# A change to a kernel

A Trainium2 kernel in raw Bass. Each change is traced through the code before it is run; then its result is given, and at the end why.

## The inputs

From the reference program:

~~~python
kernel_name = 'mk_decoder_postln_d1_seqx_r8_a3f4e9'
~~~

The reference program's inputs, by name, type and shape:

~~~text
x: float32 [4, 256, 256]
ctx_2048: float32 [4, 256, 256]
L0_attn_Wq1: float32 [256, 128]
L0_attn_Wq2: float32 [128, 512]
L0_attn_Wk1: float32 [256, 128]
L0_attn_Wk2: float32 [128, 512]
L0_attn_Wv: float32 [256, 512]
L0_attn_Wo: float32 [512, 256]
L0_attn_norm_w: float32 [512]
L0_ffn_w_gate: float32 [1024, 256]
L0_ffn_w_up: float32 [1024, 256]
L0_ffn_w_down: float32 [256, 1024]
~~~

## The kernel

This version passes the check below. Parts that the changes do not touch are left out, as marked.

~~~python
from contextlib import ExitStack
import concourse.bass as bass
from concourse import mybir
F32 = mybir.dt.float32
F32R = mybir.dt.float32r
ALU = mybir.AluOpType
ACT = mybir.ActivationFunctionType
AX_X = mybir.AxisListType.X
P = 128
B = 4
T = 256
TT = T // P
E = 256
EC = E // P
HD = 128
C = 512
CC = C // P
H = 8
D = T // H
Q = P // D
HP = H // 2
F = 1024
FC = F // P
FP = FC // 2
# ... lines 25 to 93 stand in the diff
    for name, starts in PLAN.items():
        if name.split(".")[0] == engine:
# ... lines 96 to 102 stand in the diff
            return stack.enter_context(nc.sbuf_tensor(name, shape, dt))
        def sem(name):
            return stack.enter_context(nc.semaphore(name))
        def halves(name, shape):
            return sb(name + "_hi", shape, F32R), sb(name + "_lo", shape, F32R)
        w_low = halves("w_low", [P, 2, EC, HD])
        w_high = halves("w_high", [P, 2, C])
        w_v = halves("w_v", [P, EC, C])
        w_o = halves("w_o", [P, CC, E])
# ... lines 112 to 123 stand in the diff
        dec = sb("dec", [P, CC, T])
        hid = sb("hid", [P, CC, T])
        gat = sb("gat", [P, CC, T])
        o = halves("o", [P, CC, T])
# ... lines 128 to 147 stand in the diff
        ms = sb("ms", [P, TT])
        rms = sb("rms", [P, TT])
        bn = sb("bn", [P, 3, TT, 6])
        mv = sb("mv", [P, 3, TT, 2])
        ve = sb("ve", [P, 3, TT])
# ... lines 153 to 161 stand in the diff
        high_w_hi, high_w_lo = sem("high_w_hi"), sem("high_w_lo")
        v_w_hi, v_w_lo = sem("v_w_hi"), sem("v_w_lo")
        o_scaled, o_w_hi, o_w_lo = sem("o_scaled"), sem("o_w_hi"), sem("o_w_lo")
        ffn_w_hi, ffn_w_lo = sem("ffn_w_hi"), sem("ffn_w_lo")
        xt_hi, xt_lo = sem("xt_hi"), sem("xt_lo")
        consts, const_v = sem("consts"), sem("const_v")
        low_done, low_hi, low_lo = sem("low_done"), sem("low_hi"), sem("low_lo")
        value_done, decay_done, query_done = sem("value_done"), sem("decay_done"), sem("query_done")
        tan1, tan2, dec_done, kv_done = sem("tan1"), sem("tan2"), sem("dec_done"), sem("kv_done")
        state_done, qtan, silu_done, out_done = sem("state_done"), sem("qtan"), sem("silu_done"), sem("out_done")
        sq_done, o_hi, o_lo = sem("sq_done"), sem("o_hi"), sem("o_lo")
        squares_done, sq_turned, ms_done, rms_done = sem("squares_done"), sem("sq_turned"), sem("ms_done"), sem("rms_done")
        mixed_done = sem("mixed_done")
        added = [sem(f"added{n}") for n in range(3)]
        bn_done = [sem(f"bn_done{n}") for n in range(3)]
        mv_done = [sem(f"mv_done{n}") for n in range(3)]
        ve_done = [sem(f"ve_done{n}") for n in range(3)]
        rstd_done = [sem(f"rstd_done{n}") for n in range(3)]
        normed = [sem(f"normed{n}") for n in range(3)]
# ... lines 181 to 197 stand in the diff
            held = [None] * len(ring)
            n = 0
# ... lines 200 to 204 left out
                    n += 1
        def wait_freed(pe, step):
# ... lines 207 to 221 stand in the diff
                    sp.wait_ge(x1_lo, b - 1)
                sp.dma_start(res_i[:, b % 2, :, :].rearrange("p t e -> p (t e)"), x[b]).then_inc(in_x[b % 2], 16)
# ... lines 224 to 227 left out
            def stack_rows(dst, parts, b, done):
                for n, src in enumerate(parts):
                    to = dst[n * D:(n + 1) * D, :, :].rearrange("p (j t) e -> p j (t e)", j=Q)
                    sp.dma_start(to.bitcast(F32), src[:, :, :].rearrange("p t e -> p (t e)").bitcast(F32)).then_inc(done, 16)
            def stack_ctx(b):
# ... lines 233 to 245 stand in the diff
                sp.dma_start(x1_dram[b], res_i[:, b % 2, :, :].rearrange("p t e -> p (t e)")).then_inc(x_out, 16)
# ... lines 247 to 279 stand in the diff
                elif (kind, b) != ("xt", 0):
                    do[kind](b)
            sp.wait_ge(stored, 16 * B)
        @block.tensor
        def _(pe):
            def product(dst, weights, moving, terms, last=None):
                n = 0
                for term in terms:
                    for wn, xn in ((0, 0), (0, 1), (1, 0)):
                        ins = nc.tensor.matmul(dst, weights[wn](term), moving[xn](term),
                                               start=(n == 0), stop=(n == 3 * len(terms) - 1))
                        n += 1
                return ins
# ... lines 293 to 341 left out
            def scores(b, i):
                ps = place["scores", b, i]
                pe.wait_ge(ctx_stacked, stacks * (b + 1))
                pe.wait_ge(x_stacked, stacks * (b + 1))
                for h in range(2):
                    for c in range(EC):
# ... lines 348 to 385 stand in the diff
                ps = place["turn_x", b, i]
                pe.wait_ge(normed[1], b + 1)
                for c in range(EC):
                    for t in range(TT):
                        ins = nc.tensor.transpose(ps[:, c * T + t * P:c * T + (t + 1) * P],
                                                  res[:, b, t, c * P:(c + 1) * P], ident[:, :])
                ins.then_inc(x_turned, 1)
# ... lines 393 to 399 stand in the diff
                    for k in range(2):
                        first = (2 * i + k) * P
                        ins = product(ps[:, 2 * n + k, :], [lambda c, h=h: w[h][:, c, first:first + P] for h in (0, 1)],
                                      [lambda c, h=h: x2t[h][:, c, :] for h in (0, 1)], range(EC))
                ins.then_inc(hidden_done, 1)
# ... lines 405 to 417 stand in the diff
                wait_freed(pe, (kind, b, i))
# ... lines 419 to 436 stand in the diff
                    act.wait_ge(x_stacked, stacks * b)
                nc.scalar.activation(x1_h[0][:, :, :], res_i[:, b % 2, :, :], ACT.Copy).then_inc(x1_hi, 1)
            def low_high(b, i):
                ps = place["low", b, 0]
# ... lines 441 to 466 left out
            def outputs(b, i):
                act.wait_ge(out_done, b + 1)
                act.wait_ge(kv_done, b + 1)
                act.wait_ge(dec_done, b + 1)
                nc.scalar.activation(tan[:, :, :], dec[:, :, :], ACT.Square).then_inc(sq_done, 1)
# ... lines 472 to 491 stand in the diff
                    act.wait_ge(hidden_done, FP * b)
                nc.scalar.activation(x2t[0][:, :, :], place["turn_x", b, 0][:, :].rearrange("p (c t) -> p c t", c=EC),
                                     ACT.Copy).then_inc(x2_hi, 1)
            def gate(b, i):
# ... lines 496 to 500 left out
                nc.scalar.activation(gu[:, n % 2, :].rearrange("p (k t) -> p k t", k=2),
                                     place["hidden", b, i][:, 0:2, :], ACT.Tanh, scale=0.5).then_inc(gtan, 1)
            def g_high(b, i):
# ... lines 504 to 540 stand in the diff
                nc.vector.tensor_tensor(low[1][:, :, :], ps[:, :].rearrange("p (w t) -> p w t", w=2), low[0][:, :, :],
                                        ALU.subtract).then_inc(low_lo, 1)
            def recur(b, i):
# ... lines 544 to 547 left out
                nc.vector.scalar_tensor_tensor(out=hid[:, :, :], in0=tan[:, :, :], scalar=1.0, in1=place["value", b, 0][:, :, :],
                                               op0=ALU.subtract, op1=ALU.mult).then_inc(kv_done, 1)
# ... lines 550 to 556 left out
                nc.vector.scalar_tensor_tensor(out=gat[:, :, :], in0=gat[:, :, :], scalar=1.0, in1=place["query", b, 0][:, :, :],
                                               op0=ALU.add, op1=ALU.mult).then_inc(silu_done, 1)
# ... lines 559 to 570 left out
            def norm_stats(n, b, tile):
                if b >= 1:
                    dve.wait_ge(mv_done[n], TT * b)
                for t in range(TT):
                    nc.vector.bn_stats(bn[:, n, t, :], tile[:, t, :]).then_inc(bn_done[n], 1)
                if b >= 1:
                    dve.wait_ge(normed[n], b)
                for t in range(TT):
                    dve.wait_ge(bn_done[n], TT * b + t + 1)
                    nc.vector.bn_aggr(mv[:, n, t, :], bn[:, n, t, :]).then_inc(mv_done[n], 1)
# ... lines 581 to 592 left out
                    ins = nc.vector.scalar_tensor_tensor(out=x_i[:, t, :], in0=place["mixed", b, 0][:, t * E:(t + 1) * E],
                                                         scalar=rms[:, t:t + 1], in1=x_i[:, t, :],
                                                         op0=ALU.mult, op1=ALU.add)
# ... lines 596 to 598 left out
            def norm1(b, i):
                x_i = res_i[:, b % 2, :, :]
                norm_apply(0, b, x_i)
            def x1_rest(b, i):
# ... lines 603 to 637 stand in the diff
                dve.wait_ge(x_moved[b], 16)
                nc.vector.tensor_tensor(res[:, b, :, :], res[:, b, :, :], inv_b[:, :, :], ALU.add).then_inc(added[1], 1)
                dve.wait_ge(added[1], b + 1)
                norm_stats(1, b, res[:, b, :, :])
            def norm2(b, i):
# ... lines 643 to 645 left out
                nc.vector.tensor_tensor(x2t[1][:, :, :], place["turn_x", b, 0][:, :].rearrange("p (c t) -> p c t", c=EC),
                                        x2t[0][:, :, :], ALU.subtract).then_inc(x2_lo, 1)
            def gate(b, i):
                n = FP * b + i
                ps = place["hidden", b, i]
                v = gu[:, n % 2, :].rearrange("p (k t) -> p k t", k=2)
                dve.wait_ge(gtan, n + 1)
                nc.vector.scalar_tensor_tensor(out=v, in0=v, scalar=1.0, in1=ps[:, 0:2, :], op0=ALU.add,
                                               op1=ALU.mult).then_inc(gate_done, 1)
# ... lines 655 to 671 stand in the diff
        @block.gpsimd
        def _(pool):
            nc.gpsimd.memset(ident[:, :], 0.0).then_inc(consts, 1)
            nc.gpsimd.memset(power[:, :], -0.5).then_inc(consts, 1)
# ... lines 676 to 688 stand in the diff
                pool.wait_ge(in_ctx, 16 * (b + 1))
                if b >= 1:
                    pool.wait_ge(ctx_stacked, stacks * b)
                same(ctx_h[0][:, :, :], ctx_raw[:, :, :]).then_inc(ctx_hi, 1)
                pool.wait_ge(ctx_hi, b + 1)
                nc.gpsimd.tensor_tensor(ctx_h[1][:, :, :], ctx_raw[:, :, :], ctx_h[0][:, :, :], ALU.subtract).then_inc(ctx_lo, 1)
# ... lines 695 to 715 stand in the diff
                    pool.wait_ge(mixed_done, b)
                nc.gpsimd.tensor_tensor(o[1][:, :, :], dec[:, :, :], o[0][:, :, :], ALU.subtract).then_inc(o_lo, 1)
            def inv_root(out, var, factor, eps, ve_, done_ve, done, b):
# ... lines 719 to 731 left out
            def g_rest(b, i):
                n = FP * b + i
# ... lines 734 to 743 stand in the diff
           L0_attn_norm_w, L0_ffn_w_gate, L0_ffn_w_up, L0_ffn_w_down):
# ... lines 745 to 749 left out
    def channels(z):
        return z.transpose(0, 2, 1).reshape(B, EC, P, T).transpose(0, 2, 1, 3).reshape(B, P, EC * T)
# ... lines 752 to 754 left out
    wq1, wk1, wq2, wk2, wv, wo, norm_w, gate, up, down = (np.asarray(w) for w in (
        L0_attn_Wq1, L0_attn_Wk1, L0_attn_Wq2, L0_attn_Wk2, L0_attn_Wv, L0_attn_Wo, L0_attn_norm_w,
        L0_ffn_w_gate, L0_ffn_w_up, L0_ffn_w_down))
    arrays = {
# ... lines 759 to 765 stand in the diff
        "wo": rows(wo),
        "norm": norm_w.reshape(CC, P).T,
        "w_ffn": np.concatenate([rows(gate.T), rows(up.T), rows(down.T)], axis=1).reshape(P, 6, 1024),
# ... lines 769 to 777 left out
~~~

## The check

Each version is built for the chip and then run in the instruction-level simulator with its race detector on. The run must end, and the outputs must be finite and agree with the reference within bounds. A version can fail by a data race, a semaphore race, a deadlock, NaN or inf, wrong values, a read of memory that it has not written, or a refusal by the build. The simulator fills memory that was never written with NaN and refuses most reads of bytes that still belong to an earlier tile. The race detector takes semaphore waits and drains, with what follows from them, as order. Queue order serves between TensorE's matmuls and transposes, except in the row-tile case below; on another engine it does not order a compute instruction's write after an earlier compute instruction's read, whatever the distance. It also counts as data races, when nothing orders them, two engines on one PSUM bank and 32-partition quadrant, reads included; two matmuls from different row tiles of one tiling mode into one bank and quadrant; and two Pool instructions in which different Q7 cores both read or both write the same 16 partitions, the cores being counted from each operand's start partition. A wait on an engine's compute instruction covers its earlier compute instructions. Most reads of SBUF or PSUM bytes last written under another tensor's name are refused, padding included.

## Change 1, to the kernel above

~~~diff
--- before.py
+++ after.py
@@ -25,69 +25,68 @@
 RMS_EPS = 1e-6
 LN_EPS = 1e-5
 STACK = 3 * D
-ROWS = STACK + 2
 ATT_SCALE = float(D) ** -0.5
 PLAN = {
-    "pe.low": [[0.0], [11.0], [22.0], [34.0]],
-    "pe.decay": [[1.6], [12.6], [23.6], [35.6]],
-    "pe.value": [[3.2], [14.2], [25.2], [37.2]],
-    "pe.query": [[5.9], [16.9], [27.9], [39.9]],
-    "pe.squares": [[14.0], [25.0], [36.0], [48.0]],
-    "pe.mixed": [[15.0], [26.0], [37.0], [49.0]],
-    "pe.scores": [[23.0, 24.0, 25.0, 26.0], [36.0, 37.0, 38.0, 39.0], [49.0, 50.0, 51.0, 52.0], [65.0, 66.0, 67.0, 68.0]],
-    "pe.turn_max": [[28.0], [41.0], [54.0], [70.0]],
-    "pe.shifted": [[32.0, 33.0, 34.0, 35.0], [45.0, 46.0, 47.0, 48.0], [58.0, 59.0, 60.0, 61.0], [74.0, 75.0, 76.0, 77.0]],
-    "pe.sums": [[37.0], [50.0], [63.0], [79.0]],
-    "pe.context": [[38.0], [51.0], [64.0], [80.0]],
-    "pe.turn_x": [[43.0], [56.0], [69.0], [85.0]],
-    "pe.hidden": [[46.0, 49.0, 52.0, 55.0], [62.0, 65.0, 68.0, 71.0], [80.0, 83.0, 86.0, 89.0], [100.0, 103.0, 106.0, 109.0]],
-    "pe.down": [[59.0, 61.6], [75.0, 77.6], [93.0, 95.6], [113.0, 115.6]],
-    "act.xt": [[-0.2], [10.8], [21.8], [33.8]],
-    "act.low": [[1.4], [12.4], [23.4], [35.4]],
-    "act.decay": [[3.0], [14.0], [25.0], [37.0]],
-    "act.query": [[6.8], [17.8], [28.8], [40.8]],
-    "act.outputs": [[11.0], [22.0], [33.0], [45.0]],
-    "act.x1": [[20.0], [31.0], [42.0], [54.0]],
-    "act.negate": [[29.0], [42.0], [55.0], [71.0]],
-    "act.exp": [[33.0, 34.0, 35.0, 36.0], [46.0, 47.0, 48.0, 49.0], [59.0, 60.0, 61.0, 62.0], [75.0, 76.0, 77.0, 78.0]],
-    "act.x2": [[44.0], [57.0], [70.0], [86.0]],
-    "act.gate": [[49.0, 52.0, 55.0, 58.0], [65.0, 68.0, 71.0, 74.0], [83.0, 86.0, 89.0, 92.0], [103.0, 106.0, 109.0, 112.0]],
-    "act.g": [[51.0, 54.0, 57.0, 60.0], [67.0, 70.0, 73.0, 76.0], [85.0, 88.0, 91.0, 94.0], [105.0, 108.0, 111.0, 114.0]],
-    "dve.xt": [[0.0], [11.0], [22.0], [34.0]],
-    "dve.low": [[1.7], [12.7], [23.7], [35.7]],
-    "dve.recur": [[6.0], [17.0], [28.0], [40.0]],
-    "dve.silu": [[7.0], [18.0], [29.0], [41.0]],
-    "dve.squares": [[14.5], [25.5], [36.5], [48.5]],
-    "dve.mixed": [[17.5], [28.5], [39.5], [51.5]],
-    "dve.norm1": [[19.0], [30.0], [41.0], [53.0]],
-    "dve.x1": [[20.1], [31.1], [42.1], [54.1]],
-    "dve.max": [[24.0, 25.0, 26.0, 27.0], [37.0, 38.0, 39.0, 40.0], [50.0, 51.0, 52.0, 53.0], [66.0, 67.0, 68.0, 69.0]],
-    "dve.negate": [[29.1], [42.1], [55.1], [71.1]],
-    "dve.spread": [[38.0], [51.0], [64.0], [80.0]],
-    "dve.weigh": [[40.0], [53.0], [66.0], [82.0]],
-    "dve.norm2": [[42.0], [55.0], [68.0], [84.0]],
-    "dve.x2": [[44.1], [57.1], [70.1], [86.1]],
-    "dve.gate": [[49.5, 52.5, 55.5, 58.5], [65.5, 68.5, 71.5, 74.5], [83.5, 86.5, 89.5, 92.5], [103.5, 106.5, 109.5, 112.5]],
-    "dve.down": [[62.0, 64.6], [78.0, 80.6], [96.0, 98.6], [116.0, 118.6]],
-    "dve.norm3": [[66.5], [82.5], [100.5], [120.5]],
-    "pool.outputs": [[9.0], [20.0], [31.0], [43.0]],
-    "pool.rms": [[14.8], [25.8], [36.8], [48.8]],
-    "pool.norm1": [[18.0], [29.0], [40.0], [52.0]],
-    "pool.ctx": [[3.0], [30.0], [42.0], [60.0]],
-    "pool.norm2": [[41.0], [54.0], [67.0], [83.0]],
-    "pool.g": [[51.5, 54.5, 57.5, 60.5], [67.5, 70.5, 73.5, 76.5], [85.5, 88.5, 91.5, 94.5], [105.5, 108.5, 111.5, 114.5]],
-    "pool.norm3": [[66.0], [82.0], [100.0], [120.0]],
-    "pool.weights": [[10.0, 13.0, 16.0, 19.0, 22.0, 25.0]],
-    "sp.xt": [[-1.0], [1.0], [20.0], [30.0]],
-    "sp.ctx": [[2.0], [26.0], [39.0], [56.0]],
-    "sp.x": [[1.5], [10.0], [30.0], [42.0]],
-    "sp.weights": [[6.0, 8.0, 10.0, 12.0, 14.0, 16.0]],
-    "sp.ctx_t": [[12.0]],
-    "sp.stack_ctx": [[8.0], [37.0], [54.0], [75.0]],
-    "sp.stack_x": [[20.5], [38.0], [55.0], [76.0]],
-    "sp.move_x": [[21.0], [32.0], [43.0], [55.0]],
-    "sp.stack_max": [[31.0], [44.0], [60.0], [83.0]],
-    "sp.store": [[80.0], [96.0], [111.0], [130.0]],
+    "pe.low": [[0.0], [60.0], [120.0], [180.0]],
+    "pe.decay": [[1.0], [61.0], [121.0], [181.0]],
+    "pe.value": [[2.0], [62.0], [122.0], [182.0]],
+    "pe.query": [[3.0], [63.0], [123.0], [183.0]],
+    "pe.squares": [[8.0], [68.0], [128.0], [188.0]],
+    "pe.mixed": [[9.0], [69.0], [129.0], [189.0]],
+    "pe.scores": [[12, 13, 14, 15], [72, 73, 74, 75], [132, 133, 134, 135], [192, 193, 194, 195]],
+    "pe.turn_exp": [[12.7, 13.7, 14.7, 15.7], [72.7, 73.7, 74.7, 75.7], [132.7, 133.7, 134.7, 135.7], [192.7, 193.7, 194.7, 195.7]],
+    "pe.inverse": [[20.5], [80.5], [140.5], [200.5]],
+    "pe.context": [[21.0], [81.0], [141.0], [201.0]],
+    "pe.turn_x": [[25.0], [85.0], [145.0], [205.0]],
+    "pe.hidden": [[30.0, 31.5, 33.0, 34.5], [90.0, 91.5, 93.0, 94.5], [150.0, 151.5, 153.0, 154.5], [210.0, 211.5, 213.0, 214.5]],
+    "pe.down": [[40.0], [100.0], [160.0], [220.0]],
+    "act.xt": [[0.0], [60.0], [120.0], [180.0]],
+    "act.low": [[0.0], [60.0], [120.0], [180.0]],
+    "act.decay": [[1.0], [61.0], [121.0], [181.0]],
+    "act.query": [[3.0], [63.0], [123.0], [183.0]],
+    "act.outputs": [[6.0], [66.0], [126.0], [186.0]],
+    "act.weights": [[12.0, 12.1, 12.2, 12.3, 12.4, 12.5]],
+    "act.x1": [[11.0], [71.0], [131.0], [191.0]],
+    "act.exp": [[12.6, 13.6, 14.6, 15.6], [72.6, 73.6, 74.6, 75.6], [132.6, 133.6, 134.6, 135.6], [192.6, 193.6, 194.6, 195.6]],
+    "act.turned": [[12.8, 13.8, 14.8, 15.8], [72.8, 73.8, 74.8, 75.8], [132.8, 133.8, 134.8, 135.8], [192.8, 193.8, 194.8, 195.8]],
+    "act.inverse": [[20.5], [80.5], [140.5], [200.5]],
+    "act.x2": [[26.0], [86.0], [146.0], [206.0]],
+    "act.gate": [[31.0, 32.5, 34.0, 35.5], [91.0, 92.5, 94.0, 95.5], [151.0, 152.5, 154.0, 155.5], [211.0, 212.5, 214.0, 215.5]],
+    "act.g": [[32.0, 33.5, 35.0, 36.5], [92.0, 93.5, 95.0, 96.5], [152.0, 153.5, 155.0, 156.5], [212.0, 213.5, 215.0, 216.5]],
+    "dve.xt": [[0.0], [60.0], [120.0], [180.0]],
+    "dve.low": [[0.0], [60.0], [120.0], [180.0]],
+    "dve.recur": [[4.0], [64.0], [124.0], [184.0]],
+    "dve.silu": [[5.0], [65.0], [125.0], [185.0]],
+    "dve.squares": [[8.0], [68.0], [128.0], [188.0]],
+    "dve.mixed": [[9.0], [69.0], [129.0], [189.0]],
+    "dve.norm1": [[10.0], [70.0], [130.0], [190.0]],
+    "dve.x1": [[11.0], [71.0], [131.0], [191.0]],
+    "dve.max": [[12.4, 13.4, 14.4, 15.4], [72.4, 73.4, 74.4, 75.4], [132.4, 133.4, 134.4, 135.4], [192.4, 193.4, 194.4, 195.4]],
+    "dve.invert": [[20.0], [80.0], [140.0], [200.0]],
+    "dve.weigh": [[22.0], [82.0], [142.0], [202.0]],
+    "dve.norm2": [[23.0], [83.0], [143.0], [203.0]],
+    "dve.x2": [[26.0], [86.0], [146.0], [206.0]],
+    "dve.gate": [[31.0, 32.5, 34.0, 35.5], [91.0, 92.5, 94.0, 95.5], [151.0, 152.5, 154.0, 155.5], [211.0, 212.5, 214.0, 215.5]],
+    "dve.down": [[40.0], [100.0], [160.0], [220.0]],
+    "dve.norm3": [[45.0], [105.0], [165.0], [225.0]],
+    "pool.wo": [[-1.0]],
+    "pool.outputs": [[6.0], [66.0], [126.0], [186.0]],
+    "pool.rms": [[8.5], [68.5], [128.5], [188.5]],
+    "pool.norm1": [[10.0], [70.0], [130.0], [190.0]],
+    "pool.ctx": [[9.0], [69.0], [129.0], [189.0]],
+    "pool.norm2": [[23.0], [83.0], [143.0], [203.0]],
+    "pool.g": [[32.0, 33.5, 35.0, 36.5], [92.0, 93.5, 95.0, 96.5], [152.0, 153.5, 155.0, 156.5], [212.0, 213.5, 215.0, 216.5]],
+    "pool.norm3": [[45.0], [105.0], [165.0], [225.0]],
+    "pool.weights": [[12.0, 12.1, 12.2, 12.3, 12.4, 12.5, 12.6, 12.7, 12.8, 12.9, 13.0, 13.1]],
+    "sp.xt": [[0.0], [60.0], [120.0], [180.0]],
+    "sp.ctx": [[1.0], [13], [73], [133]],
+    "sp.x": [[5.0], [65.0], [125.0], [185.0]],
+    "sp.weights": [[0.5, 0.6, 0.7, 0.8, 0.9, 1.0]],
+    "sp.ctx_t": [[1.2], [20.0], [80.0], [140.0]],
+    "sp.stack_ctx": [[9.0], [69.0], [129.0], [189.0]],
+    "sp.stack_x": [[11.0], [71.0], [131.0], [191.0]],
+    "sp.move_x": [[14.0], [74.0], [134.0], [194.0]],
+    "sp.store": [[50.0], [110.0], [170.0], [230.0]],
 }
 def in_order(engine):
     out = []
@@ -96,7 +95,7 @@
             out += [(start, len(out), name.split(".")[1], b, i)
                     for b, parts in enumerate(starts) for i, start in enumerate(parts)]
     return [(name, b, i) for _, _, name, b, i in sorted(out)]
-PAIR_KINDS = ("value", "decay", "query", "scores", "shifted", "hidden")
+PAIR_KINDS = ("value", "decay", "query", "scores", "turn_exp", "hidden", "down")
 def decoder_layer(nc, xT, x, ctx, ctxT, w1, w2, wv, wo, norm, w_ffn, out, x1_dram):
     with ExitStack() as stack:
         def sb(name, shape, dt=F32):
@@ -112,12 +111,10 @@
         w_gate = halves("w_gate", [P, EC, F])
         w_up = halves("w_up", [P, EC, F])
         w_down = halves("w_down", [P, FC, E])
-        prob = sb("prob", [P, H, EC, E])
-        raw = prob[:, :, :, :].rearrange("p (s h) c e -> p s (h c e)", s=4)
         normw = sb("normw", [P, CC])
         res_i = sb("res_i", [P, 2, TT, E])
         res = sb("res", [P, B, TT, E])
-        xt_raw = sb("xt_raw", [P, 2, EC, T])
+        xt_raw = res[:, :, :, :].rearrange("p b t e -> p b (t e)")
         xt = halves("xt", [P, 2, EC, T])
         low = halves("low", [P, 2, T])
         tan = sb("tan", [P, CC, T])
@@ -128,20 +125,24 @@
         ctx_raw = sb("ctx_raw", [P, TT, E])
         ctx_h = halves("ctx_h", [P, TT, E])
         x1_h = halves("x1_h", [P, TT, E])
-        ctx_t = sb("ctx_t", [P, B, EC, T])
+        ctx_t = sb("ctx_t", [P, 2, EC, T])
         c_stack = sb("c_stack", [P, H, E], F32R)
         x_stack = sb("x_stack", [P, H, E], F32R)
         top = sb("top", [P, H, EC])
-        neg = halves("neg", [2 * H, P])
-        sum_t = sb("sum_t", [P, E // 32, 32])
-        inv = sb("inv", [P, TT, E // 32])
+        shift = sb("shift", [P, H, EC])
+        numer = sb("numer", [P, 2, 4, E])
+        prob = sb("prob", [P, H, EC, E])
+        total = sb("total", [P, H, EC])
+        inv_wide = sb("inv_wide", [P, TT, EC, Q, D])
+        raw = [prob[:, 2 * s:2 * s + 2, :, :].rearrange("p h c e -> p (h c e)") for s in range(4)]
+        raw += [numer[:, s, :, :].rearrange("p h e -> p (h e)") for s in range(2)]
+        ffn_raw = [raw[s] for s in (4, 5, 0, 1, 2, 3)]
         inv_b = sb("inv_b", [P, TT, E])
         x2t = halves("x2t", [P, EC, T])
         gu = sb("gu", [P, 2, 2 * T])
         g = halves("g", [P, FC, T])
         ident = sb("ident", [P, P])
         ones = sb("ones", [P, D])
-        pick = sb("pick", [P, TT, D])
         quarter = sb("quarter", [P, 1])
         power = sb("power", [P, TT])
         sq_t = sb("sq_t", [P, TT, 32])
@@ -153,9 +154,9 @@
         rstd = sb("rstd", [P, 3, TT])
         pair = [stack.enter_context(nc.psum_tensor(f"pair{i}", [P, 4, 256], F32)) for i in range(3)]
         single = [stack.enter_context(nc.psum_tensor(f"single{i}", [P, 512], F32)) for i in range(2)]
-        in_xt = [sem("in_xt0"), sem("in_xt1")]
+        in_xt = [sem(f"in_xt{b}") for b in range(B)]
         in_x = [sem("in_x0"), sem("in_x1")]
-        in_ctx, in_ctxt = sem("in_ctx"), sem("in_ctxt")
+        in_ctx, in_ctxt = sem("in_ctx"), [sem("in_ctxt0"), sem("in_ctxt1")]
         in_low, in_high, in_v, in_o, in_norm = (sem(n) for n in ("in_low", "in_high", "in_v", "in_o", "in_norm"))
         in_ffn = [sem(f"in_ffn{c}") for c in range(6)]
         low_w_hi, low_w_lo = sem("low_w_hi"), sem("low_w_lo")
@@ -181,17 +182,16 @@
         ctx_hi, ctx_lo, ctx_stacked = sem("ctx_hi"), sem("ctx_lo"), sem("ctx_stacked")
         x1_hi, x1_lo, x_stacked, x_moved = sem("x1_hi"), sem("x1_lo"), sem("x_stacked"), [sem(f"x_moved{b}") for b in range(B)]
         x_out = sem("x_out")
-        scores_done, top_done, top_turned = sem("scores_done"), sem("top_done"), sem("top_turned")
-        neg_hi, neg_lo, neg_stacked = sem("neg_hi"), sem("neg_lo"), sem("neg_stacked")
-        shifted_done, exp_done, sums_done, context_done = sem("shifted_done"), sem("exp_done"), sem("sums_done"), sem("context_done")
-        sum_turned, inv_done, inv_spread, weighed = sem("sum_turned"), sem("inv_done"), sem("inv_spread"), sem("weighed")
+        scores_done, top_done, shift_done, exp_done = sem("scores_done"), sem("top_done"), sem("shift_done"), sem("exp_done")
+        exp_turned, prob_done, context_done = sem("exp_turned"), sem("prob_done"), sem("context_done")
+        inv_done, inv_turned, inv_spread, weighed = sem("inv_done"), sem("inv_turned"), sem("inv_spread"), sem("weighed")
         x_turned, x2_hi, x2_lo = sem("x_turned"), sem("x2_hi"), sem("x2_lo")
         hidden_done, gtan, gate_done, g_done = sem("hidden_done"), sem("gtan"), sem("gate_done"), sem("g_done")
         g_hi, g_lo, down_done = sem("g_hi"), sem("g_lo"), sem("down_done")
         stored = sem("stored")
-        freed_by = {"value": kv_done, "decay": tan1, "query": silu_done, "scores": top_done,
-                    "shifted": exp_done, "hidden": g_done, "low": low_lo, "squares": sq_turned,
-                    "mixed": added[0], "turn_max": neg_lo, "sums": sum_turned, "context": weighed,
+        freed_by = {"value": kv_done, "decay": tan1, "query": silu_done, "scores": exp_done,
+                    "turn_exp": prob_done, "hidden": g_done, "low": low_lo, "squares": sq_turned,
+                    "mixed": added[0], "inverse": inv_spread, "context": weighed,
                     "turn_x": x2_lo, "down": added[2]}
         place, before = {}, {}
         for ring, kinds in ((pair, True), (single, False)):
@@ -207,15 +207,19 @@
             if before[step] is not None:
                 kind, b, i = before[step]
                 pe.wait_ge(freed_by[kind], len(PLAN["pe." + kind][b]) * b + i + 1)
+        def ffn_chunk(c, first, end):
+            w = (w_gate, w_gate, w_up, w_up, w_down, w_down)[c]
+            k = c % 2
+            if c < 4:
+                return [x[:, k, first * E:end * E] for x in w]
+            return [x[:, 4 * k + first:4 * k + end, :].rearrange("p k n -> p (k n)") for x in w]
         stacks = 16 * 3
         block = stack.enter_context(nc.Block())
         @block.sync
         def _(sp):
             out_v = out.rearrange("b (t p) e -> b p t e", p=P)
             def load_xt(b):
-                if b >= 2:
-                    sp.wait_ge(xt_lo, b - 1)
-                sp.dma_start(xt_raw[:, b % 2, :, :].rearrange("p c t -> p (c t)"), xT[b]).then_inc(in_xt[b % 2], 16)
+                sp.dma_start(xt_raw[:, b, :], xT[b]).then_inc(in_xt[b], 16)
             def load_x(b):
                 if b >= 2:
                     sp.wait_ge(x_out, 16 * (b - 1))
@@ -233,13 +237,13 @@
                 sp.wait_ge(ctx_hi, b + 1)
                 sp.wait_ge(ctx_lo, b + 1)
                 if b >= 1:
-                    sp.wait_ge(shifted_done, HP * b)
+                    sp.wait_ge(scores_done, HP * b)
                 stack_rows(c_stack, (ctx_h[0], ctx_h[1], ctx_h[0]), b, ctx_stacked)
             def stack_x(b):
                 sp.wait_ge(x1_hi, b + 1)
                 sp.wait_ge(x1_lo, b + 1)
                 if b >= 1:
-                    sp.wait_ge(shifted_done, HP * b)
+                    sp.wait_ge(scores_done, HP * b)
                 stack_rows(x_stack, (x1_h[0], x1_h[0], x1_h[1]), b, x_stacked)
             def move_x(b):
                 sp.wait_ge(normed[0], b + 1)
@@ -247,33 +251,25 @@
                 sp.wait_ge(x_out, 16 * (b + 1))
                 sp.dma_start(res[:, b, :, :].rearrange("p t e -> p (t e)"),
                              x1_dram[b].rearrange("(d j) e -> j d e", j=Q)).then_inc(x_moved[b], 16)
-            def stack_max(b):
-                for n, ready in ((0, neg_hi), (1, neg_lo)):
-                    sp.wait_ge(ready, b + 1)
-                    if b >= 1 and n == 0:
-                        sp.wait_ge(shifted_done, HP * b)
-                    row = x_stack[STACK + n:STACK + n + 1, :, :].rearrange("p h (c m) -> p (h c) m", c=EC)
-                    sp.dma_start(row.bitcast(F32), neg[n][:, :].bitcast(F32)).then_inc(neg_stacked, 16)
             def load_ffn(c):
-                slot = c % 4
-                if c < 4:
-                    sp.wait_ge([low_w_lo, high_w_lo, v_w_lo, o_w_lo][c], 1)
-                else:
-                    sp.wait_ge(ffn_w_lo, c - 3)
-                sp.dma_start(raw[:, slot, :], w_ffn[:, c, :]).then_inc(in_ffn[c], 16)
+                if c >= 2:
+                    sp.wait_ge([low_w_lo, high_w_lo, v_w_lo, o_w_lo][c - 2], 1)
+                sp.dma_start(ffn_raw[c], w_ffn[:, c, :]).then_inc(in_ffn[c], 16)
             def store(b):
                 sp.wait_ge(normed[2], b + 1)
                 sp.dma_start(out_v[b], res[:, b, :, :]).then_inc(stored, 16)
             def load_ctx_t(b):
-                sp.dma_start(ctx_t[:, :, :, :].rearrange("p b c t -> p (b c t)"), ctxT).then_inc(in_ctxt, 16)
-            sp.dma_start(raw[:, 0, 0:2 * EC * HD], w1).then_inc(in_low, 16)
+                if b >= 2:
+                    sp.wait_ge(context_done, b - 1)
+                sp.dma_start(ctx_t[:, b % 2, :, :].rearrange("p c t -> p (c t)"), ctxT[b]).then_inc(in_ctxt[b % 2], 16)
+            sp.dma_start(raw[0][:, 0:2 * EC * HD], w1).then_inc(in_low, 16)
             load_xt(0)
-            sp.dma_start(raw[:, 1, :], w2).then_inc(in_high, 16)
-            sp.dma_start(raw[:, 2, :], wv).then_inc(in_v, 16)
+            sp.dma_start(raw[1], w2).then_inc(in_high, 16)
+            sp.dma_start(raw[2], wv).then_inc(in_v, 16)
             sp.dma_start(normw[:, :], norm).then_inc(in_norm, 16)
-            sp.dma_start(raw[:, 3, :], wo).then_inc(in_o, 16)
+            sp.dma_start(raw[3], wo).then_inc(in_o, 16)
             do = {"xt": load_xt, "x": load_x, "ctx": load_ctx, "ctx_t": load_ctx_t, "stack_ctx": stack_ctx,
-                  "stack_x": stack_x, "move_x": move_x, "stack_max": stack_max, "store": store}
+                  "stack_x": stack_x, "move_x": move_x, "store": store}
             for kind, b, i in in_order("sp"):
                 if kind == "weights":
                     load_ffn(i)
@@ -348,38 +344,35 @@
                         ins = nc.tensor.matmul(ps[:, 2 * h + c, :], x_stack[0:STACK, 2 * i + h, c * P:(c + 1) * P],
                                                c_stack[0:STACK, 2 * i + h, :], start=True, stop=True)
                 ins.then_inc(scores_done, 1)
-            def turn_max(b, i):
-                ps = place["turn_max", b, i]
-                pe.wait_ge(consts, 7)
-                pe.wait_ge(top_done, HP * (b + 1))
-                nc.tensor.transpose(ps[0:2 * H, 0:P], top[:, :, :].rearrange("p h c -> p (h c)"), ident[:, :]).then_inc(top_turned, 1)
-            def shifted(b, i):
-                ps = place["shifted", b, i]
-                pe.wait_ge(neg_stacked, 32 * (b + 1))
+            def turn_exp(b, i):
+                ps = place["turn_exp", b, i]
+                n = HP * b + i
+                pe.wait_ge(consts, 3)
+                pe.wait_ge(exp_done, n + 1)
                 for h in range(2):
+                    for k in range(EC):
+                        for c in range(EC):
+                            ins = nc.tensor.transpose(ps[:, 2 * h + k, c * P:(c + 1) * P],
+                                                      numer[:, n % 2, 2 * h + c, k * P:(k + 1) * P], ident[:, :])
+                ins.then_inc(exp_turned, 1)
+            def inverse(b, i):
+                ps = place["inverse", b, i]
+                pe.wait_ge(inv_done, b + 1)
+                for t in range(TT):
                     for c in range(EC):
-                        ins = nc.tensor.matmul(ps[:, 2 * h + c, :], c_stack[0:ROWS, 2 * i + h, c * P:(c + 1) * P],
-                                               x_stack[0:ROWS, 2 * i + h, :], start=True, stop=True)
-                ins.then_inc(shifted_done, 1)
-            def sums(b, i):
-                ps = place["sums", b, i]
-                pe.wait_ge(exp_done, HP * (b + 1))
-                for n in range(TT * EC):
-                    t, c = n // EC, n % EC
-                    for j in range(Q):
-                        ins = nc.tensor.matmul(ps[j * D:(j + 1) * D, 0:E], pick[:, t, :], prob[:, TT * j + t, c, :],
-                                               start=(n == 0), stop=(n == TT * EC - 1))
-                ins.then_inc(sums_done, 1)
+                        ins = nc.tensor.transpose(ps[:, t * E + c * P:t * E + (c + 1) * P],
+                                                  inv_wide[:, t, c, :, :].rearrange("p j d -> p (j d)"), ident[:, :])
+                ins.then_inc(inv_turned, 1)
             def context(b, i):
                 ps = place["context", b, i]
-                if b == 0:
-                    pe.wait_ge(in_ctxt, 16)
+                pe.wait_ge(prob_done, HP * (b + 1))
+                pe.wait_ge(in_ctxt[b % 2], 16 * (b // 2 + 1))
                 for t in range(TT):
                     for c in range(EC):
                         for j in range(Q):
                             first = t * P + j * D
                             ins = nc.tensor.matmul(ps[j * D:(j + 1) * D, t * E:(t + 1) * E],
-                                                   ctx_t[:, b, c, first:first + D], prob[:, TT * j + t, c, :],
+                                                   ctx_t[:, b % 2, c, first:first + D], prob[:, TT * j + t, c, :],
                                                    start=(c == 0), stop=(c == EC - 1))
                 ins.then_inc(context_done, 1)
             def turn_x(b, i):
@@ -393,7 +386,7 @@
             def hidden(b, i):
                 ps = place["hidden", b, i]
                 if b == 0 and i == 0:
-                    pe.wait_ge(ffn_w_lo, 4)
+                    pe.wait_ge(ffn_w_lo, 8)
                 pe.wait_ge(x2_hi, b + 1)
                 pe.wait_ge(x2_lo, b + 1)
                 for n, w in enumerate((w_gate, w_up)):
@@ -405,13 +398,19 @@
             def down(b, i):
                 ps = place["down", b, i]
                 if b == 0:
-                    pe.wait_ge(ffn_w_lo, 6)
-                pe.wait_ge(g_hi, FP * (b + 1))
-                pe.wait_ge(g_lo, FP * (b + 1))
-                product(ps[:, 0:E], [lambda c, h=h: g[h][:, c, i * P:(i + 1) * P] for h in (0, 1)],
-                        [lambda c, h=h: w_down[h][:, c, :] for h in (0, 1)], range(FC)).then_inc(down_done, 1)
+                    pe.wait_ge(ffn_w_lo, 12)
+                for chunks in (range(FC - 2), range(FC - 2, FC)):
+                    ready = FP * b + (chunks[-1] + 1) // 2
+                    pe.wait_ge(g_hi, ready)
+                    pe.wait_ge(g_lo, ready)
+                    for t in range(TT):
+                        for c in chunks:
+                            for n, (gn, wn) in enumerate(((0, 0), (0, 1), (1, 0))):
+                                ins = nc.tensor.matmul(ps[:, 2 * t, :], g[gn][:, c, t * P:(t + 1) * P], w_down[wn][:, c, :],
+                                                       start=(c == 0 and n == 0), stop=(c == FC - 1 and n == 2))
+                ins.then_inc(down_done, 1)
             do = {"low": low_proj, "value": value_proj, "squares": squares, "mixed": mixed, "scores": scores,
-                  "turn_max": turn_max, "shifted": shifted, "sums": sums, "context": context,
+                  "turn_exp": turn_exp, "inverse": inverse, "context": context,
                   "turn_x": turn_x, "hidden": hidden, "down": down,
                   "decay": lambda b, i: high_proj("decay", b, i), "query": lambda b, i: high_proj("query", b, i)}
             for kind, b, i in in_order("pe"):
@@ -419,18 +418,23 @@
                 do[kind](b, i)
         @block.scalar
         def _(act):
+            def high(hi, raw_, done):
+                nc.scalar.activation(hi, raw_, ACT.Copy).then_inc(done, 1)
             def xt_high(b, i):
                 s = b % 2
-                act.wait_ge(in_xt[s], 16 * (b // 2 + 1))
+                act.wait_ge(in_xt[b], 16)
                 if b >= 2:
                     act.wait_ge(value_done, b - 1)
                     act.wait_ge(low_done, b - 1)
-                nc.scalar.activation(xt[0][:, s, :, :], xt_raw[:, s, :, :], ACT.Copy).then_inc(xt_hi, 1)
+                high(xt[0][:, s, :, :].rearrange("p c t -> p (c t)"), xt_raw[:, b, :], xt_hi)
                 if b == 0:
                     act.wait_ge(in_high, 16)
-                    nc.scalar.activation(w_high[0][:, :, :], raw[:, 1, :].rearrange("p (w n) -> p w n", w=2), ACT.Copy).then_inc(high_w_hi, 1)
+                    high(w_high[0][:, :, :].rearrange("p w n -> p (w n)"), raw[1], high_w_hi)
                     act.wait_ge(in_v, 16)
-                    nc.scalar.activation(w_v[0][:, :, :], raw[:, 2, :].rearrange("p (c n) -> p c n", c=EC), ACT.Copy).then_inc(v_w_hi, 1)
+                    high(w_v[0][:, :, :].rearrange("p c n -> p (c n)"), raw[2], v_w_hi)
+            def ffn_high(b, i):
+                act.wait_ge(in_ffn[i], 16)
+                high(ffn_chunk(i, 0, 4)[0], ffn_raw[i], ffn_w_hi)
             def x1_high(b, i):
                 act.wait_ge(normed[0], b + 1)
                 if b >= 1:
@@ -472,20 +476,35 @@
                 if b >= 1:
                     act.wait_ge(mixed_done, b)
                 nc.scalar.activation(o[0][:, :, :], dec[:, :, :], ACT.Copy).then_inc(o_hi, 1)
-            def negate(b, i):
-                act.wait_ge(top_turned, b + 1)
-                if b >= 1:
-                    act.wait_ge(neg_stacked, 32 * b)
-                nc.scalar.activation(neg[0][:, :], place["turn_max", b, 0][0:2 * H, 0:P], ACT.Copy, scale=-1.0).then_inc(neg_hi, 1)
             def exp(b, i):
-                act.wait_ge(shifted_done, HP * b + i + 1)
-                if b == 0 and i == 0:
-                    act.wait_ge(ffn_w_lo, 6)
+                n = HP * b + i
+                act.wait_ge(shift_done, n + 1)
+                if n < 2:
+                    act.wait_ge(ffn_w_lo, 2 * (n + 1))
+                if n >= 2:
+                    act.wait_ge(exp_turned, n - 1)
+                if b >= 1:
+                    act.wait_ge(inv_done, b)
+                for h in range(2):
+                    for c in range(EC):
+                        ins = nc.scalar.activation(numer[:, n % 2, 2 * h + c, :], place["scores", b, i][:, 2 * h + c, :], ACT.Exp,
+                                                   bias=shift[:, 2 * i + h, c:c + 1], scale=ATT_SCALE,
+                                                   accum_out=total[:, 2 * i + h, c:c + 1])
+                ins.then_inc(exp_done, 1)
+            def keep_turned(b, i):
+                act.wait_ge(exp_turned, HP * b + i + 1)
+                if b == 0:
+                    act.wait_ge(ffn_w_lo, [4, 6, 8, 12][i])
                 if b >= 1:
                     act.wait_ge(context_done, b)
-                    act.wait_ge(sums_done, b)
                 nc.scalar.activation(prob[:, 2 * i:2 * i + 2, :, :].rearrange("p h c e -> p (h c) e"),
-                                     place["shifted", b, i][:, :, :], ACT.Exp, scale=ATT_SCALE).then_inc(exp_done, 1)
+                                     place["turn_exp", b, i][:, :, :], ACT.Copy).then_inc(prob_done, 1)
+            def keep_inverse(b, i):
+                act.wait_ge(inv_turned, b + 1)
+                if b >= 1:
+                    act.wait_ge(added[1], b)
+                nc.scalar.activation(inv_b[:, :, :], place["inverse", b, 0][:, :].rearrange("p (t e) -> p t e", t=TT),
+                                     ACT.Copy).then_inc(inv_spread, 1)
             def x2_high(b, i):
                 act.wait_ge(x_turned, b + 1)
                 if b >= 1:
@@ -504,37 +523,34 @@
                 n = FP * b + i
                 act.wait_ge(g_done, n + 1)
                 if b >= 1:
-                    act.wait_ge(down_done, TT * b)
+                    act.wait_ge(down_done, b)
                 nc.scalar.activation(g[0][:, 2 * i:2 * i + 2, :], gu[:, n % 2, :].rearrange("p (k t) -> p k t", k=2),
                                      ACT.Copy).then_inc(g_hi, 1)
-            do = {"xt": xt_high, "x1": x1_high, "low": low_high, "decay": decay, "query": query, "outputs": outputs, "negate": negate,
-                  "exp": exp, "x2": x2_high, "gate": gate, "g": g_high}
+            do = {"xt": xt_high, "x1": x1_high, "low": low_high, "decay": decay, "query": query, "outputs": outputs, "weights": ffn_high,
+                  "exp": exp, "turned": keep_turned, "inverse": keep_inverse, "x2": x2_high, "gate": gate, "g": g_high}
             for kind, b, i in in_order("act"):
                 do[kind](b, i)
         @block.vector
         def _(dve):
             nc.vector.memset(quarter[:, :], 0.25)
             nc.vector.memset(ones[:, :], 1.0).then_inc(const_v, 1)
+            def rest(halves_, pattern, raw_, done):
+                hi, lo = (x.rearrange(pattern) for x in halves_)
+                nc.vector.tensor_tensor(lo, raw_, hi, ALU.subtract).then_inc(done, 1)
             def split_xt(b, i):
                 s = b % 2
-                dve.wait_ge(in_xt[s], 16 * (b // 2 + 1))
-                if b >= 2:
-                    dve.wait_ge(value_done, b - 1)
                 dve.wait_ge(xt_hi, b + 1)
-                nc.vector.tensor_tensor(xt[1][:, s, :, :], xt_raw[:, s, :, :], xt[0][:, s, :, :], ALU.subtract).then_inc(xt_lo, 1)
+                rest([x[:, s, :, :] for x in xt], "p c t -> p (c t)", xt_raw[:, b, :], xt_lo)
                 if b == 0:
                     dve.wait_ge(high_w_hi, 1)
-                    nc.vector.tensor_tensor(w_high[1][:, :, :], raw[:, 1, :].rearrange("p (w n) -> p w n", w=2),
-                                            w_high[0][:, :, :], ALU.subtract).then_inc(high_w_lo, 1)
+                    rest([x[:, :, :] for x in w_high], "p w n -> p (w n)", raw[1], high_w_lo)
                     dve.wait_ge(v_w_hi, 1)
-                    nc.vector.tensor_tensor(w_v[1][:, :, :], raw[:, 2, :].rearrange("p (c n) -> p c n", c=EC),
-                                            w_v[0][:, :, :], ALU.subtract).then_inc(v_w_lo, 1)
-            raw_low = raw[:, 0, 0:2 * EC * HD].rearrange("p (w n) -> p w n", w=2)
-            low_view = [w[:, :, :, :].rearrange("p w c n -> p w (c n)") for w in w_low]
+                    rest([x[:, :, :] for x in w_v], "p c n -> p (c n)", raw[2], v_w_lo)
+            low_raw = raw[0][:, 0:2 * EC * HD]
             dve.wait_ge(in_low, 16)
-            nc.vector.tensor_copy(low_view[0], raw_low).then_inc(low_w_hi, 1)
+            nc.vector.tensor_copy(w_low[0][:, :, :, :].rearrange("p w c n -> p (w c n)"), low_raw).then_inc(low_w_hi, 1)
             dve.wait_ge(low_w_hi, 1)
-            nc.vector.tensor_tensor(low_view[1], raw_low, low_view[0], ALU.subtract).then_inc(low_w_lo, 1)
+            rest([x[:, :, :, :] for x in w_low], "p w c n -> p (w c n)", low_raw, low_w_lo)
             def low_rest(b, i):
                 ps = place["low", b, 0]
                 dve.wait_ge(low_hi, b + 1)
@@ -603,35 +619,25 @@
                 dve.wait_ge(x1_hi, b + 1)
                 nc.vector.tensor_tensor(x1_h[1][:, :, :], res_i[:, b % 2, :, :], x1_h[0][:, :, :], ALU.subtract).then_inc(x1_lo, 1)
             def maximum(b, i):
-                dve.wait_ge(scores_done, HP * b + i + 1)
-                if b >= 1:
-                    dve.wait_ge(top_turned, b)
-                nc.vector.tensor_reduce(top[:, 2 * i:2 * i + 2, :].rearrange("p h c -> p (h c)"),
-                                        place["scores", b, i][:, :, :], AX_X, ALU.max).then_inc(top_done, 1)
-            def negate_rest(b, i):
-                dve.wait_ge(neg_hi, b + 1)
-                if b >= 1:
-                    dve.wait_ge(neg_stacked, 32 * b)
-                nc.vector.scalar_tensor_tensor(out=neg[1][:, :], in0=place["turn_max", b, 0][0:2 * H, 0:P], scalar=-1.0,
-                                               in1=neg[0][:, :], op0=ALU.mult, op1=ALU.subtract).then_inc(neg_lo, 1)
-            def spread(b, i):
-                dve.wait_ge(sums_done, b + 1)
-                if b >= 1:
-                    dve.wait_ge(inv_done, b)
-                nc.vector.transpose(sum_t[:, :, :].rearrange("p a c -> p (a c)"), place["sums", b, 0][:, 0:E]).then_inc(sum_turned, 1)
-                dve.wait_ge(sum_turned, b + 1)
-                if b >= 1:
-                    dve.wait_ge(inv_spread, TT * b)
-                nc.vector.reciprocal(inv[:, :, :], sum_t[:, :, :].rearrange("p a (t r) -> p t a r", t=TT)[:, :, :, 0]).then_inc(inv_done, 1)
-                dve.wait_ge(inv_done, b + 1)
-                if b >= 1:
-                    dve.wait_ge(added[1], b)
-                for t in range(TT):
-                    nc.vector.transpose(inv_b[:, t, :].rearrange("p (a c) -> p a c", c=32),
-                                        inv[:, t, :].unsqueeze(2).to_broadcast([P, E // 32, 32])).then_inc(inv_spread, 1)
+                n = HP * b + i
+                dve.wait_ge(scores_done, n + 1)
+                if b >= 1:
+                    dve.wait_ge(exp_done, HP * (b - 1) + i + 1)
+                tops = top[:, 2 * i:2 * i + 2, :].rearrange("p h c -> p (h c)")
+                nc.vector.tensor_reduce(tops, place["scores", b, i][:, :, :], AX_X, ALU.max).then_inc(top_done, 1)
+                dve.wait_ge(top_done, n + 1)
+                nc.vector.tensor_scalar(shift[:, 2 * i:2 * i + 2, :].rearrange("p h c -> p (h c)"), tops, -ATT_SCALE, 0.0,
+                                        ALU.mult, ALU.add).then_inc(shift_done, 1)
+            def invert(b, i):
+                dve.wait_ge(exp_done, HP * (b + 1))
+                if b >= 1:
+                    dve.wait_ge(inv_turned, b)
+                nc.vector.reciprocal(inv_wide[:, :, :, :, :],
+                                     total[:, :, :].rearrange("p (j t) c -> p t c j", t=TT).unsqueeze(4)
+                                     .to_broadcast([P, TT, EC, Q, D])).then_inc(inv_done, 1)
             def weigh(b, i):
                 dve.wait_ge(context_done, b + 1)
-                dve.wait_ge(inv_spread, TT * (b + 1))
+                dve.wait_ge(inv_spread, b + 1)
                 nc.vector.tensor_tensor(inv_b[:, :, :], place["context", b, 0][:, :].rearrange("p (t e) -> p t e", t=TT),
                                         inv_b[:, :, :], ALU.mult).then_inc(weighed, 1)
                 dve.wait_ge(weighed, b + 1)
@@ -655,17 +661,16 @@
                 dve.wait_ge(gate_done, n + 1)
                 nc.vector.tensor_tensor(v, v, ps[:, 2:4, :], ALU.mult).then_inc(g_done, 1)
             def add_down(b, i):
-                dve.wait_ge(down_done, TT * b + i + 1)
+                dve.wait_ge(down_done, b + 1)
                 dve.wait_ge(normed[1], b + 1)
-                nc.vector.scalar_tensor_tensor(out=res[:, b, i, :], in0=place["down", b, i][:, 0:E], scalar=0.5,
-                                               in1=res[:, b, i, :], op0=ALU.mult, op1=ALU.add).then_inc(added[2], 1)
-                if i == TT - 1:
-                    dve.wait_ge(added[2], TT * (b + 1))
-                    norm_stats(2, b, res[:, b, :, :])
+                nc.vector.scalar_tensor_tensor(out=res[:, b, :, :], in0=place["down", b, 0][:, 0:2 * TT:2, :], scalar=0.5,
+                                               in1=res[:, b, :, :], op0=ALU.mult, op1=ALU.add).then_inc(added[2], 1)
+                dve.wait_ge(added[2], b + 1)
+                norm_stats(2, b, res[:, b, :, :])
             def norm3(b, i):
                 norm_apply(2, b, res[:, b, :, :])
             do = {"xt": split_xt, "low": low_rest, "recur": recur, "silu": silu, "squares": turn_squares,
-                  "mixed": add_mixed, "x1": x1_rest, "norm1": norm1, "max": maximum, "negate": negate_rest, "spread": spread,
+                  "mixed": add_mixed, "x1": x1_rest, "norm1": norm1, "max": maximum, "invert": invert,
                   "weigh": weigh, "norm2": norm2, "x2": x2_rest, "gate": gate, "down": add_down, "norm3": norm3}
             for kind, b, i in in_order("dve"):
                 do[kind](b, i)
@@ -676,13 +681,7 @@
             pool.wait_ge(consts, 2)
             nc.gpsimd.affine_select(out=ident[:, :], in_=ident[:, :], compare_op=ALU.not_equal, fill=1.0, base=0,
                                     pattern=[[-1, P]], channel_multiplier=1).then_inc(consts, 1)
-            nc.gpsimd.memset(pick[:, :, :], 0.0).then_inc(consts, 1)
-            pool.wait_ge(consts, 4)
-            for t in range(TT):
-                nc.gpsimd.memset(pick[:, t, t * D // 2:(t + 1) * D // 2], 1.0).then_inc(consts, 1)
-            pool.wait_ge(consts, 6)
-            nc.gpsimd.memset(c_stack[STACK:ROWS, :, :].bitcast(F32), 1.0).then_inc(consts, 1)
-            pool.wait_ge(consts, 7)
+            pool.wait_ge(consts, 3)
             def same(out, in_):
                 return nc.gpsimd.tensor_scalar(out, in_, 1.0, 0.0, ALU.mult, ALU.add)
             def split_ctx(b):
@@ -695,21 +694,18 @@
             def split_wo():
                 pool.wait_ge(in_norm, 16)
                 pool.wait_ge(in_o, 16)
-                ro = raw[:, 3, :].rearrange("p (c n) -> p c n", c=CC)
+                ro = raw[3].rearrange("p (c n) -> p c n", c=CC)
                 for c in range(CC):
                     nc.gpsimd.tensor_scalar(ro[:, c, :], ro[:, c, :], normw[:, c:c + 1], 1.0, ALU.mult, ALU.mult).then_inc(o_scaled, 1)
                 pool.wait_ge(o_scaled, CC)
                 same(w_o[0][:, :, :], ro).then_inc(o_w_hi, 1)
                 pool.wait_ge(o_w_hi, 1)
                 nc.gpsimd.tensor_tensor(w_o[1][:, :, :], ro, w_o[0][:, :, :], ALU.subtract).then_inc(o_w_lo, 1)
-            def split_ffn(c):
-                pool.wait_ge(in_ffn[c], 16)
-                w = (w_gate, w_gate, w_up, w_up, w_down, w_down)[c]
-                k = c % 2
-                hi, lo = (x[:, k, :] if c < 4 else x[:, 4 * k:4 * k + 4, :].rearrange("p k n -> p (k n)") for x in w)
-                same(hi, raw[:, c % 4, :]).then_inc(ffn_w_hi, 1)
-                pool.wait_ge(ffn_w_hi, c + 1)
-                nc.gpsimd.tensor_tensor(lo, raw[:, c % 4, :], hi, ALU.subtract).then_inc(ffn_w_lo, 1)
+            def ffn_rest(b, i):
+                pool.wait_ge(ffn_w_hi, i // 2 + 1)
+                first = 2 * (i % 2)
+                hi, lo = ffn_chunk(i // 2, first, first + 2)
+                nc.gpsimd.tensor_tensor(lo, ffn_raw[i // 2][:, first * E:(first + 2) * E], hi, ALU.subtract).then_inc(ffn_w_lo, 1)
             def outputs(b, i):
                 pool.wait_ge(o_hi, b + 1)
                 if b >= 1:
@@ -734,10 +730,9 @@
                 pool.wait_ge(g_hi, n + 1)
                 nc.gpsimd.tensor_tensor(g[1][:, 2 * i:2 * i + 2, :], gu[:, n % 2, :].rearrange("p (k t) -> p k t", k=2),
                                         g[0][:, 2 * i:2 * i + 2, :], ALU.subtract).then_inc(g_lo, 1)
-            split_wo()
             do = {"outputs": outputs, "rms": rms_root, "norm1": lambda b, i: norm_root(0, b),
                   "norm2": lambda b, i: norm_root(1, b), "norm3": lambda b, i: norm_root(2, b), "g": g_rest,
-                  "weights": lambda b, i: split_ffn(i), "ctx": lambda b, i: split_ctx(b)}
+                  "weights": ffn_rest, "wo": lambda b, i: split_wo(), "ctx": lambda b, i: split_ctx(b)}
             for kind, b, i in in_order("pool"):
                 do[kind](b, i)
 def kernel(x, ctx_2048, L0_attn_Wq1, L0_attn_Wq2, L0_attn_Wk1, L0_attn_Wk2, L0_attn_Wv, L0_attn_Wo,
@@ -759,7 +754,7 @@
         "xT": channels(x),
         "x": interleaved(x),
         "ctx": interleaved(c),
-        "ctxT": channels(c).transpose(1, 0, 2).reshape(P, B * EC * T),
+        "ctxT": channels(c),
         "w1": np.concatenate([rows(wq1), rows(wk1)], axis=1),
         "w2": np.concatenate([wq2, wk2], axis=1),
         "wv": rows(wv),
~~~

### Trace

1. The hunks in order.
- PLAN is rewritten. `turn_exp`, `inverse`, `invert`, `turned`, `act.weights` (6 parts) and `pool.weights` (12 parts) are new. `turn_max`, `shifted`, `sums`, `negate`, `spread` and `stack_max` go. `down` has one part per batch.
- PAIR_KINDS gains `turn_exp` and `down`.
- `xt_raw` becomes a view of `res`. `ctx_t` shrinks to 2 slots.
- `neg`, `sum_t`, `inv` and `pick` go. `shift`, `numer`, `total` and `inv_wide` come. `raw` becomes six pieces: four of `prob`, two of `numer`. `ffn_raw` reorders them.
- Semaphores: `in_xt` per batch, `in_ctxt` per slot, and `freed_by` remapped.
- SP: new waits in `load_xt`, `load_ffn`, `load_ctx_t` and the stacks.
- PE: `turn_exp`, `inverse`, `context`, `down`.
- ACT: `ffn_high`, `exp` with bias and accumulator, `keep_turned`, `keep_inverse`.
- DVE: `rest`, `maximum` with shift, `invert`, `add_down`.
- Pool: `ffn_rest` in halves, `split_wo` from PLAN.
- Host: `ctxT` stays per batch.

2. Space. Added bytes per partition: `numer` 2·4·256·4 = 8192, `shift` and `total` 128, `inv_wide` 2·2·4·32·4 = 2048, sum 10368. Removed: `xt_raw` 4096, half of `ctx_t` 4096, `sum_t` 1024, `inv` 64, `neg` 1024, `pick` 256, sum 10560. The net is 192 bytes less than the passing version, so space does not refuse it.

3. PSUM. `down` now uses a pair tensor of 4 KiB, two banks. Its groups go to `ps[:, 2 * t, :]`: offsets 0 and 2 KiB, so the two open groups of t = 0 and 1 lie in different banks. The skill's PSUM page says a second `first_mm` would clear the first group's bits only within one bank and quadrant, so interleaving by chunks keeps both sums. `add_down` reads `0:2 * TT:2`, the same two rows.

4. Does `xt_raw` in `res` collide with `move_x`? `move_x(b)` waits `normed[0] >= b + 1`. That increment comes after the projections of batch b, which need xt's split, the last reader of `xt_raw[:, b, :]`. Both are the tensor `res`, so the name rule holds too. Closed by `sp.wait_ge(normed[0], b + 1)`.

5. Softmax algebra. `numer` holds exp(scale·s − scale·max) with row m on the partition, and `total[:, h, c]` its row sum. `turn_exp` puts block (c, k) at row 2h+k, column c·P, so `prob[:, h, k, :]` has the context row on partitions. `inv_wide[:, t, c, j, d]` takes head TT·j+t, and its transpose gives partition j·32+d, matching the rows that `context` writes. The values fit.

6. `numer` slots against FFN staging. `ffn_raw = [raw[s] for s in (4, 5, 0, 1, 2, 3)]`, so chunk 0 is in `numer` slot 0 and chunk 1 in slot 1. `ffn_rest` runs 12 times, two per chunk, each raising `ffn_w_lo` by 1. Chunk 0 is finished at 2 and chunk 1 at 4. `exp` waits `2 * (n + 1)`: 2 for n = 0, 4 for n = 1. Those match.

7. `prob` against FFN staging. Chunk 2 is in `raw[0]`, which is `prob[:, 0:2]`; chunk 3 in `prob[:, 2:4]`; chunk 4 in `prob[:, 4:6]`; chunk 5 in `prob[:, 6:8]`. Pool reads chunk 2 at i = 4 and 5, so it is finished at `ffn_w_lo` = 6. Chunks 3, 4 and 5 are finished at 8, 10 and 12. `keep_turned` writes `prob[:, 2 * i:2 * i + 2]` after `act.wait_ge(ffn_w_lo, [4, 6, 8, 12][i])`. For i = 0 the wait is 4, where chunk 2 needs 6; for i = 1 it is 6 against 8; for i = 2 it is 8 against 10; only i = 3 matches.

8. Does another wait supply the missing order for i = 0? `exp_turned >= 1` comes from PE, which waited `exp_done >= 1` from ACT. ACT waited `shift_done >= 1` from DVE and `ffn_w_lo >= 2`. DVE waited `scores_done >= 1`. PE's scores waited on the two stacks, whose Pool ancestors are `pool.ctx` at 9.0 and `pool.norm1` at 10.0. The Pool weights stand at 12.0 to 13.1, after both. `wait_freed` for the first `turn_exp` can only lead to an earlier pair user, none of which depends on Pool's weight work. ACT's own `ffn_high(2)` precedes in the ACT queue and orders the hi read, but not Pool's lo read. So nothing orders Pool's `tensor_tensor(lo, ffn_raw[2]...)` at i = 4 or 5 before ACT's write of `prob[:, 0:2]`.

9. Is it close in time as well? ACT runs six `ffn_high` copies of 1024 elements just after `x1_high`, about 1 µs each. Pool needs twelve two-input subtractions of 512 elements, about 1.1 µs each at 2.6 cycles per element, some 13 µs. The x stacking, scores and maximum take a few microseconds, so batch 0's first `turned` may well meet Pool in mid-chunk. Whether the bytes collide or not, the pair is unordered.

10. Deadlock first? `load_ffn(2..5)` wait for `low_w_lo`, `high_w_lo`, `v_w_lo`, `o_w_lo`, all fed by the prologue DMAs and `pool.wo` at -1. PE has `turn_exp(0,0)` at 12.7 before scores(0,1) at 13, which needs only exp(0,0); that needs chunk 0. `down` waits 12, after Pool's weights. No cycle appears.

11. Remaining waits. `context` waits `prob_done` and `in_ctxt[b % 2]`, and the slot reload waits `context_done >= b - 1`. `invert` waits `exp_done` for `total`, and `exp` waits `inv_done >= b`. `shift` is rewritten after `exp_done >= HP * (b - 1) + i + 1`. `keep_inverse` waits `added[1] >= b`. `reciprocal` over four free dims, one of step 0, is the least familiar operand; its t and c dims merge to step 1, so three remain, and the Trainium skill states no limit that it breaks.

12. The fault found is the write of `prob` by `keep_turned` for batch 0, parts 0 to 2, against Pool's reads of `ffn_raw[2..4]`, each wait being 2 short. It holds on every schedule as a missing order, while wrong FFN weights would follow only on some. The forecast is a data race in SBUF.

Verdict before the run: it fails with a data race (chance of passing: 4 in 100).

### Result

The version failed with a data race.

~~~text
RaceCondition: Single-core race (core 0)
WRITE(prob) without proper synchronization with prior op READ(prob) which is Pool instruction #26, but this WRITE is only synchronized with Pool instructions through #25.
Prior Instruction I-2640 :  PL TensorTensor wait:S[ffn_w_hi]>=3 out=[dt.float32r@w_up_lo_set:[[2048, 128], [1, 512]]] in=[dt.float32@prob_set:[[4096, 128], [1, 512]], dt.float32r@w_up_hi_set:[[2048, 128], [1, 512]]] op=AluOpType.subtract  update:S[ffn_w_lo]++1
Current Instruction I-1768 : ACT Activation wait:S[ffn_w_lo]>=4 out=[dt.float32@prob_set:[[4096, 128], [1, 1024]]] in=[dt.float32@pair1_set:[[1024, 128], [1, 1024]], 0, 1, 0] func=ActivationFunctionType.Copy  update:S[prob_done]++1
~~~

## Trying a fix

Steps 7 and 8 found this. READ(prob) is Pool #26 with `ffn_w_hi` >= 3, the first half of chunk 2; the ACT write waits `ffn_w_lo` >= 4, ordered only through #25. Parts 0, 1 and 2 each need two more increments; 12 is right.

~~~diff
--- before.py
+++ after.py
@@ -495,5 +495,5 @@
                 act.wait_ge(exp_turned, HP * b + i + 1)
                 if b == 0:
-                    act.wait_ge(ffn_w_lo, [4, 6, 8, 12][i])
+                    act.wait_ge(ffn_w_lo, [6, 8, 10, 12][i])
                 if b >= 1:
                     act.wait_ge(context_done, b)
~~~

Each part of `prob` is now written only after both Pool halves of its chunk, which themselves follow ACT's high copy. All six `act.weights` parts stand before the first `turned`, and Pool's weights wait on nothing that follows it, so the longer waits close no cycle. Space and semaphore counts stay the same. The remaining risk is a later fault that the first race hid, in the new softmax or in lines left out. Chance of passing: 84 in 100.

The patched version passed the check.

The run confirms the cause: with the list at 6, 8, 10, 12 no race is reported and the outputs agree; the patched version was not run on a chip. The patch cures the fault and adds no more order than needed, since each value is the count at which that chunk's second half is done. For batch 0 each of the first three copies can no longer overlap Pool's reads of the chunk that it overwrites; it may still overlap the reads of later chunks.

## Why change 1 failed

The deciding rule is the check's: a write on one engine after a compute instruction's read on another needs a path of waits or drains to it from that read, or from a later compute instruction of the reading engine. Before the change, `exp` waited `ffn_w_lo, 6` before its first `prob` write, with one increment per chunk and six chunks, so all staging reads were done. The Trainium skill's overview page calls unsynchronised concurrent access to the same memory a real hazard. On a chip Pool could subtract from turned softmax numerators and spoil the low weights; whether the timing meets was not run.

The trace in hindsight. Steps 7 and 8 decided it: the counts against the list, then no other path from Pool's reads to ACT's write.

Step 1 is false in "SP: new waits in `load_xt`". The diff removes `sp.wait_ge(xt_lo, b - 1)` there and adds none; step 4 does not depend on it. Step 1 also lists `pool.weights` as new; the passing kernel already had it with 6 parts, and the change makes them 12. Its "`ctxT` stays per batch" fits only the new code: before the change the host laid all batches side by side in one `[P, B * EC * T]` array.

Step 8 gives a wrong reason where it says that `ffn_high(2)` "precedes in the ACT queue and orders the hi read". By the check, queue order on ACT does not order a write after an earlier read. That read is ordered because `exp_turned` follows PE's wait on `exp_done`, and a wait on `exp` covers ACT's earlier instructions. The conclusion about Pool's read stands.

Step 9 is a timing estimate, not run. The pass of the patched version, which changes only that list, settles for the simulator the doubts on the `reciprocal` operand, the `down` groups and deadlock in steps 3, 10 and 11.

To carry over. When a change splits the work behind a semaphore into more increments or lets a staging buffer be reused piece by piece, recount for each reused piece the value at which its last reader is done, using the new chunk-to-buffer map.
